# Finer interleaving of the layer 1 MoE-input normalisation on the Scalar engine and of the expert-output combine on the Vector engine

A Trainium2 kernel in raw Bass, reviewed for correctness before it was run.

## The reference

~~~python
import numpy as np
import jax
import jax.numpy as jnp
def _softmax(x, axis=-1):
    return jax.nn.softmax(x, axis=axis)
def _gelu(x):
    return jax.nn.gelu(x, approximate=True)
def _silu(x):
    return jax.nn.silu(x)
def _sigmoid(x):
    return jax.nn.sigmoid(x)
def _layernorm(x, axis=-1, eps=1e-05):
    m = jnp.mean(x, axis=axis, keepdims=True)
    v = jnp.var(x, axis=axis, keepdims=True)
    return (x - m) / jnp.sqrt(v + eps)
def _scatter_add(tgt, idx, src, axis=0):
    return tgt.at[idx].add(src)
def _segment_sum(src, seg, n):
    return jax.ops.segment_sum(src, seg, n)
kernel_name = 'mk_adaln_d2_jaxref_r8_a4f2d6'
def setup_inputs(seed: int=0):
    np.random.seed(seed)
    _w = jnp.asarray
    def _L0_attn_setup():
        import jax, jax.numpy as jnp
        import numpy as np
        D_MODEL = 128
        HEADS = 16
        SCALE = float(np.sqrt(D_MODEL / HEADS))
        key = jax.random.key(seed)
        ks = jax.random.split(key, 5)
        B, S, D = (4, 256, D_MODEL)
        q = jax.random.normal(ks[0], (B, S, D), dtype=jnp.float32)
        init = 0.02
        wq = jax.random.normal(ks[1], (D, D), dtype=jnp.float32) * init
        wk = jax.random.normal(ks[2], (D, D), dtype=jnp.float32) * init
        wv = jax.random.normal(ks[3], (D, D), dtype=jnp.float32) * init
        wo = jax.random.normal(ks[4], (D, D), dtype=jnp.float32) * init
        return {'q': q, 'wq': wq, 'wk': wk, 'wv': wv, 'wo': wo}
    _L0_attn_in = _L0_attn_setup()
    def _L0_ffn_setup():
        import jax, jax.numpy as jnp
        import numpy as np
        from jax import lax
        LOKAL_GRUP = 7
        TOP_K = 2
        EPS = 1e-08
        CACHE_BONUS = 0.1
        def _route(tokens, uzman_embeddings, onbellek_durumu):
            sim = tokens @ uzman_embeddings.T
            _, local_idx = lax.top_k(sim, LOKAL_GRUP)
            t_norm = tokens / (jnp.linalg.norm(tokens, axis=-1, keepdims=True) + EPS)
            e_norm = uzman_embeddings / (jnp.linalg.norm(uzman_embeddings, axis=-1, keepdims=True) + EPS)
            local_embs = e_norm[local_idx]
            scores = jnp.einsum('nld,nd->nl', local_embs, t_norm)
            scores = scores + CACHE_BONUS * onbellek_durumu[local_idx]
            top_scores, top_local = lax.top_k(scores, TOP_K)
            global_idx = jnp.take_along_axis(local_idx, top_local, axis=1)
            weights = jax.nn.softmax(top_scores, axis=-1)
            return (global_idx, lax.stop_gradient(weights))
        key = jax.random.key(seed)
        ks = jax.random.split(key, 6)
        B, S, D, E, H = (2, 256, 128, 8, 512)
        return {'x': jax.random.normal(ks[0], (B, S, D), jnp.float32), 'uzman_embeddings': jax.random.normal(ks[1], (E, D), jnp.float32) * 0.01, 'W1': jax.random.normal(ks[2], (E, D, H), jnp.float32) * 0.02, 'b1': jax.random.normal(ks[3], (E, H), jnp.float32) * 0.02, 'W2': jax.random.normal(ks[4], (E, H, D), jnp.float32) * 0.02, 'b2': jax.random.normal(ks[5], (E, D), jnp.float32) * 0.02, 'onbellek_durumu': jnp.ones((E,), jnp.float32)}
    _L0_ffn_in = _L0_ffn_setup()
    _L0_c = _w((lambda *s: np.random.randn(*s).astype(np.float32) * 0.05)(8, 128))
    _L0_wmod = _w((lambda *s: np.random.randn(*s).astype(np.float32) * 0.05)(128, 6 * 128) * 128 ** (-0.5))
    def _L1_attn_setup():
        import jax, jax.numpy as jnp
        import numpy as np
        DIM = 128
        key = jax.random.key(seed)
        kx, kw = jax.random.split(key)
        x = jax.random.normal(kx, (4, 256, DIM), dtype=jnp.float32)
        W_qkv = jax.random.normal(kw, (3 * DIM, DIM), dtype=jnp.float32) * DIM ** (-0.5)
        return {'x': x, 'W_qkv': W_qkv}
    _L1_attn_in = _L1_attn_setup()
    def _L1_ffn_setup():
        import jax, jax.numpy as jnp
        import numpy as np
        E, D, H = (8, 128, 512)
        B, S = (4, 512)
        TEMPERATURE = 1.0
        key = jax.random.key(seed)
        ks = jax.random.split(key, 7)
        sc = 0.02
        return {'x': jax.random.normal(ks[0], (B, S, D), dtype=jnp.float32), 'W1': jax.random.normal(ks[1], (E, D, H), dtype=jnp.float32) * sc, 'b1': jax.random.normal(ks[2], (E, H), dtype=jnp.float32) * sc, 'W2': jax.random.normal(ks[3], (E, H, D), dtype=jnp.float32) * sc, 'b2': jax.random.normal(ks[4], (E, D), dtype=jnp.float32) * sc, 'Wr': jax.random.normal(ks[5], (D, E), dtype=jnp.float32) * sc, 'br': jax.random.normal(ks[6], (E,), dtype=jnp.float32) * sc}
    _L1_ffn_in = _L1_ffn_setup()
    _L1_c = _w((lambda *s: np.random.randn(*s).astype(np.float32) * 0.05)(8, 128))
    _L1_wmod = _w((lambda *s: np.random.randn(*s).astype(np.float32) * 0.05)(128, 6 * 128) * 128 ** (-0.5))
    _d = {'L0_attn_q': _L0_attn_in['q'], 'L0_attn_wq': _L0_attn_in['wq'], 'L0_attn_wk': _L0_attn_in['wk'], 'L0_attn_wv': _L0_attn_in['wv'], 'L0_attn_wo': _L0_attn_in['wo'], 'L0_ffn_uzman_embeddings': _L0_ffn_in['uzman_embeddings'], 'L0_ffn_W1': _L0_ffn_in['W1'], 'L0_ffn_b1': _L0_ffn_in['b1'], 'L0_ffn_W2': _L0_ffn_in['W2'], 'L0_ffn_b2': _L0_ffn_in['b2'], 'L0_ffn_onbellek_durumu': _L0_ffn_in['onbellek_durumu'], 'L0_c': _L0_c, 'L0_wmod': _L0_wmod, 'L1_attn_W_qkv': _L1_attn_in['W_qkv'], 'L1_ffn_W1': _L1_ffn_in['W1'], 'L1_ffn_b1': _L1_ffn_in['b1'], 'L1_ffn_W2': _L1_ffn_in['W2'], 'L1_ffn_b2': _L1_ffn_in['b2'], 'L1_ffn_Wr': _L1_ffn_in['Wr'], 'L1_ffn_br': _L1_ffn_in['br'], 'L1_c': _L1_c, 'L1_wmod': _L1_wmod}
    _x0 = _d['L0_attn_q']
    _d['L0_attn_q'] = jax.random.normal(jax.random.fold_in(jax.random.key(seed), 1), (8, 512, 128), dtype=_x0.dtype)
    del _x0
    return _d
def reference(L0_attn_q, L0_attn_wq, L0_attn_wk, L0_attn_wv, L0_attn_wo, L0_ffn_uzman_embeddings, L0_ffn_W1, L0_ffn_b1, L0_ffn_W2, L0_ffn_b2, L0_ffn_onbellek_durumu, L0_c, L0_wmod, L1_attn_W_qkv, L1_ffn_W1, L1_ffn_b1, L1_ffn_W2, L1_ffn_b2, L1_ffn_Wr, L1_ffn_br, L1_c, L1_wmod):
    def _L0_attn_ref(q, wq, wk, wv, wo):
        import jax, jax.numpy as jnp
        import numpy as np
        D_MODEL = 128
        HEADS = 16
        SCALE = float(np.sqrt(D_MODEL / HEADS))
        B, S, D = q.shape
        Q = jnp.einsum('bsd,ed->bse', q, wq)
        K = jnp.einsum('bsd,ed->bse', q, wk)
        V = jnp.einsum('bsd,ed->bse', q, wv)
        scores = jnp.einsum('bqe,bke->bqk', Q, K) / SCALE
        attn = jax.nn.softmax(scores, axis=-1)
        out = jnp.einsum('bqk,bke->bqe', attn, V)
        out = jnp.transpose(out, (0, 2, 1)).reshape(B, S, D)
        return jnp.einsum('bsd,ed->bse', out, wo)
    def _L0_ffn_ref(x, uzman_embeddings, W1, b1, W2, b2, onbellek_durumu):
        import jax, jax.numpy as jnp
        import numpy as np
        from jax import lax
        LOKAL_GRUP = 7
        TOP_K = 2
        EPS = 1e-08
        CACHE_BONUS = 0.1
        def _route(tokens, uzman_embeddings, onbellek_durumu):
            sim = tokens @ uzman_embeddings.T
            _, local_idx = lax.top_k(sim, LOKAL_GRUP)
            t_norm = tokens / (jnp.linalg.norm(tokens, axis=-1, keepdims=True) + EPS)
            e_norm = uzman_embeddings / (jnp.linalg.norm(uzman_embeddings, axis=-1, keepdims=True) + EPS)
            local_embs = e_norm[local_idx]
            scores = jnp.einsum('nld,nd->nl', local_embs, t_norm)
            scores = scores + CACHE_BONUS * onbellek_durumu[local_idx]
            top_scores, top_local = lax.top_k(scores, TOP_K)
            global_idx = jnp.take_along_axis(local_idx, top_local, axis=1)
            weights = jax.nn.softmax(top_scores, axis=-1)
            return (global_idx, lax.stop_gradient(weights))
        B, S, D = x.shape
        tokens = x.reshape(-1, D)
        global_idx, weights = _route(tokens, uzman_embeddings, onbellek_durumu)
        h = jnp.einsum('nd,edh->enh', tokens, W1) + b1[:, None, :]
        h = jax.nn.gelu(h, approximate=False)
        out_all = jnp.einsum('enh,ehd->end', h, W2) + b2[:, None, :]
        N = tokens.shape[0]
        out_sel = out_all[global_idx, jnp.arange(N)[:, None]]
        out = jnp.sum(weights[..., None] * out_sel, axis=1)
        return out.reshape(B, S, D)
    def _L1_attn_ref(x, W_qkv):
        import jax, jax.numpy as jnp
        import numpy as np
        DIM = 128
        qkv = jnp.einsum('bnd,ed->bne', x, W_qkv)
        B, N, _ = qkv.shape
        qkv = qkv.reshape(B, N, 3, DIM).transpose(2, 0, 1, 3)
        q, k, v = (qkv[0], qkv[1], qkv[2])
        scale = DIM ** (-0.5)
        attn = jnp.einsum('bnd,bmd->bnm', q * scale, k)
        attn = jax.nn.softmax(attn, axis=-1)
        out = jnp.einsum('bnm,bmd->bnd', attn, v)
        return out
    def _L1_ffn_ref(x, W1, b1, W2, b2, Wr, br):
        import jax, jax.numpy as jnp
        import numpy as np
        E, D, H = (8, 128, 512)
        B, S = (4, 512)
        TEMPERATURE = 1.0
        routing_logits = (x @ Wr + br) / TEMPERATURE
        routing_probs = jax.nn.softmax(routing_logits, axis=-1)
        indices = jnp.argmax(routing_probs, axis=-1)
        out = jnp.zeros_like(x)
        num_experts = W1.shape[0]
        for i in range(num_experts):
            mask = (indices == i).astype(x.dtype)[..., None]
            xi = x * mask
            h = jax.nn.relu(xi @ W1[i] + b1[i])
            out = out + (h @ W2[i] + b2[i])
        return out
    x = L0_attn_q
    mod = (_silu(L0_c) @ L0_wmod).reshape(L0_c.shape[0], 6, 1, -1)
    sa, ca, ga, sb, cb, gb = (mod[:, 0], mod[:, 1], mod[:, 2], mod[:, 3], mod[:, 4], mod[:, 5])
    ga = (2 * (ga >= 0) - 1) * jnp.maximum(jnp.abs(ga), 0.25)
    gb = (2 * (gb >= 0) - 1) * jnp.maximum(jnp.abs(gb), 0.25)
    h = _layernorm(x, axis=-1) * (1 + ca) + sa
    x = x + ga * _L0_attn_ref(h, L0_attn_wq, L0_attn_wk, L0_attn_wv, L0_attn_wo)
    h = _layernorm(x, axis=-1) * (1 + cb) + sb
    x = x + gb * _L0_ffn_ref(h, L0_ffn_uzman_embeddings, L0_ffn_W1, L0_ffn_b1, L0_ffn_W2, L0_ffn_b2, L0_ffn_onbellek_durumu)
    mod = (_silu(L1_c) @ L1_wmod).reshape(L1_c.shape[0], 6, 1, -1)
    sa, ca, ga, sb, cb, gb = (mod[:, 0], mod[:, 1], mod[:, 2], mod[:, 3], mod[:, 4], mod[:, 5])
    ga = (2 * (ga >= 0) - 1) * jnp.maximum(jnp.abs(ga), 0.25)
    gb = (2 * (gb >= 0) - 1) * jnp.maximum(jnp.abs(gb), 0.25)
    h = _layernorm(x, axis=-1) * (1 + ca) + sa
    x = x + ga * _L1_attn_ref(h, L1_attn_W_qkv)
    h = _layernorm(x, axis=-1) * (1 + cb) + sb
    x = x + gb * _L1_ffn_ref(h, L1_ffn_W1, L1_ffn_b1, L1_ffn_W2, L1_ffn_b2, L1_ffn_Wr, L1_ffn_br)
    return x
_drawn_inputs = setup_inputs
def setup_inputs(seed=0):
    import zlib
    import numpy as np
    out = dict(_drawn_inputs(seed))
    spreads = {'L0_ffn_onbellek_durumu': (1.0, 0.6)}
    factors = {'L0_attn_wq': 8.0,
     'L0_attn_wk': 8.0,
     'L0_attn_wv': 8.0,
     'L0_attn_wo': 8.0,
     'L0_ffn_uzman_embeddings': 6.397,
     'L0_ffn_W1': 5.97,
     'L0_ffn_b1': 8.0,
     'L0_ffn_W2': 5.9,
     'L0_ffn_b2': 8.0,
     'L0_c': 5.555,
     'L0_wmod': 5.404,
     'L1_ffn_W1': 3.796,
     'L1_ffn_b1': 8.0,
     'L1_ffn_W2': 3.089,
     'L1_ffn_b2': 3.906,
     'L1_ffn_Wr': 3.449,
     'L1_ffn_br': 8.0}
    for name, (base, spread) in spreads.items():
        noise = np.random.default_rng([zlib.crc32(name.encode()), seed]).standard_normal(out[name].shape)
        drawn = base * np.exp(spread * noise) if base else spread * noise
        out[name] = jnp.asarray(drawn.astype(out[name].dtype))
    for name, factor in factors.items():
        out[name] = (out[name] * factor).astype(out[name].dtype)
    return out
~~~

## The kernel before

This version passed the check below.

Parts that the change does not touch are left out, as marked.

~~~python
from contextlib import ExitStack
import concourse.bass as bass
from concourse import mybir
P = 128
F32 = mybir.dt.float32
BF16 = mybir.dt.bfloat16
I32 = mybir.dt.int32
ALU = mybir.AluOpType
ACT = mybir.ActivationFunctionType
AX = mybir.AxisListType
NB = 8
S = 512
D = 128
J = S // P
E = 8
HID = 512
HC = HID // P
TOPK = [2, 1]
NR = [2 * E, E]
GROUPS = [(3, 5), (4, 4)]
FIRST = [(0, n) for n, _ in GROUPS]
GT = [[J * n for n in group] for group in GROUPS]
NC = [[TOPK[L] * n for n in GT[L]] for L in (0, 1)]
NT = [[c + E for c in NC[L]] for L in (0, 1)]
ALL = [sum(n) for n in NT]
MAX_GT, MAX_NC, MAX_NT = [max(max(a) for a in x) for x in (GT, NC, NT)]
RING = 8
LEAD = [3, 2]
BIAS = 4
ROUTE_AT = [[(1, 2), (1, 3), (2, 0), (2, 1), (2, 3), (3, 0), (3, 0), (3, 1)],
            [(1, 0), (1, 0), (1, 1), (1, 1), (1, 3), (2, 0), (2, 0), (2, 0)]]
RANKS_AT = [(2, 2), (1, 2)]
SP, PE, Activation, DVE = (mybir.EngineType.SP, mybir.EngineType.PE, mybir.EngineType.Activation, mybir.EngineType.DVE)
LN_EPS = 1e-5
NORM_EPS = 1e-8
CACHE_BONUS = 0.1
BIG = 3.0e38
MAGIC = 0x5F3759DF
def adaln_kernel(nc, L0_attn_q, L0_attn_wq, L0_attn_wk, L0_attn_wv, L0_attn_wo,
# ... lines 40 to 44 left out
    C_D, WMOD_D = [L0_c, L1_c], [L0_wmod, L1_wmod]
    SCALE = [(D / 16) ** -0.5, D ** -0.5]
    xs_d = [nc.dram_tensor(f"xs_scratch{g}", (max(NT[0][g], NT[1][g]) * P, D), F32, kind="Internal").ap() for g in (0, 1)]
    ys_d = [[nc.dram_tensor(f"ys_scratch{L}{g}", (NT[L][g] * P, D), F32, kind="Internal").ap() for g in (0, 1)]
            for L in (0, 1)]
    mod_d = [nc.dram_tensor(f"mod_scratch{L}", (NB, 4 * D), F32, kind="Internal").ap() for L in (0, 1)]
    b2_d = nc.dram_tensor("b2_scratch", (1, E * D), F32, kind="Internal").ap()
    ctx = ExitStack()
    with ctx:
        def sb(name, shape, dt=F32):
            return ctx.enter_context(nc.sbuf_tensor(name, shape, dt))
        def sem(name):
            return ctx.enter_context(nc.semaphore(name))
        def sem2(name):
            return [sem(f"{name}_{L}") for L in (0, 1)]
        ps_a = ctx.enter_context(nc.psum_tensor("ps_a", [P, 512], F32))
        ps_b = ctx.enter_context(nc.psum_tensor("ps_b", [P, 512], F32))
        ps_s = ctx.enter_context(nc.psum_tensor("ps_s", [P, 2, 512], F32))
        ps_p = ctx.enter_context(nc.psum_tensor("ps_p", [P, 2, 512], F32))
        ps_o = ctx.enter_context(nc.psum_tensor("ps_o", [P, 2, 512], F32))
        X = sb("X", [P, NB * J, D])
# ... lines 66 to 68 left out
        MB = sb("MB", [P, NB, 3, D])
        GBB = [sb(f"GBB_{L}", [P, NB, D]) for L in (0, 1)]
        H = sb("H", [P, NB * J, D])
# ... lines 72 to 75 left out
        V = sb("V", [P, 2, J, D])
# ... lines 77 to 87 left out
        A = [sb(f"A_{L}", [P, D]) for L in (0, 1)]
        WvT = [sb(f"WvT_{L}", [P, D]) for L in (0, 1)]
        woT = sb("woT", [P, D])
        WG = sb("WG", [P, J, D])
        RW = [sb(f"RW_{L}", [P, NR[L]]) for L in (0, 1)]
# ... lines 93 to 118 left out
        M = sb("M", [P, E * MAX_NC])
# ... lines 120 to 223 left out
        def _(sp):
# ... lines 225 to 298 left out
            for L in (0, 1):
                for q in range(NB - 1):
                    keep(L, q)
                NG, NQ = NT[L][0] // 4, ALL[L] // 4
# ... lines 303 to 337 left out
        def _(pe):
# ... lines 339 to 437 left out
            def ranks(L, g):
                n = E * NC[L][g]
                pe.wait_ge(m_ready, 2 * L + g + 1)
                if g == 0:
                    pe.wait_ge(r_ready[L], BIAS + FIRST[L][1] + 1 - L)
                    pe.wait_ge(gT_ready[L], BIAS + FIRST[L][1] + RANKS_AT[L][0] + 2)
                    if L == 0:
                        pe.wait_ge(y_add, BIAS + FIRST[0][1] + 2)
                    before, total = ps_b[:, 0:n], ps_b[:, n:2 * n]
                else:
# ... lines 448 to 511 left out
            for L in (0, 1):
                NG, NQ = NT[L][0] // 4, ALL[L] // 4
# ... lines 514 to 538 left out
                def last_post():
                    pe.wait_ge(xT_ready[L], BIAS + 3)
                    post_tr(L, NB - 1)
                    pe.wait_ge(hT2_ready[L], BIAS + NB)
                quad(L, 0, [last_post, lambda: router(L, NB - 1)])
                quad(L, 1, [lambda: None, lambda: None, lambda: None, lambda: ranks(L, 1)])
                quad(L, 2)
                if L == 0:
                    pe.wait_ge(rank_read, 2)
                    for q, part in enumerate((lambda: setup_products(1), lambda: setup_mods(1), lambda: setup_rest(1))):
                        quad(0, 3 + q)
                        part()
                with pe.Fori(3 + 3 * (1 - L), NG, 1) as q:
                    quad(L, q)
                pe.wait_ge(route_done, 2 * L + 2)
                if L == 0:
                    Q = NQ - GROUPS[0][0] - 2
# ... lines 556 to 558 left out
                    constant_rows()
                with pe.Fori(Q + 1 if L == 0 else NG, NQ - 1, 1) as q:
                    quad(L, q)
                quad(L, NQ - 1, last=True)
# ... lines 563 to 565 left out
        def _(pool):
# ... lines 567 to 586 left out
            for L in (0, 1):
# ... lines 588 to 590 left out
                last.then_inc(consts, 1)
            def normalise(L, b):
                u = b % 2
                pool.wait_ge(ln1_ready[L], BIAS + b + 1)
# ... lines 595 to 603 left out
            def scatter(L, grp):
                pool.wait_ge(route_done, 2 * L + grp + 1)
                for u in (0, 1):
                    pool.wait_ge(hkeep[L][u], 16 + 16 * ((FIRST[L][grp] + GROUPS[L][grp] + 1 - u) // 2))
                if L == 0 and grp == 0:
                    pool.wait_ge(xs_zero, 32)
                for c in range(NC[L][grp]):
                    g.indirect_dma_start(out=xs_d[grp], out_offset=bass.IndirectOffsetOnAxis(ap=slot[:, grp, c:c + 1], axis=0),
                                         in_=H[:, FIRST[L][grp] * J + c % GT[L][grp], :], in_offset=None).then_inc(scat[L][grp], 16)
            def gather(L, t):
                grp = int(t >= GT[L][0])
                if t >= RING:
                    pool.wait_ge(rows_used[L], (t - RING) // J + 1)
                for k in range(TOPK[L]):
                    c = t - FIRST[L][grp] * J + k * GT[L][grp]
                    g.indirect_dma_start(out=yg[:, t % RING, k, :], out_offset=None, in_=ys_d[L][grp],
                                         in_offset=bass.IndirectOffsetOnAxis(ap=slot[:, grp, c:c + 1], axis=0)).then_inc(gat[t % RING], 16)
            def stored_rows(L, grp):
                for h in (0, 1):
                    pool.wait_ge(st[L][h], 16 + 16 * (sum(NT[L][0:grp + 1]) // 4))
            pool.wait_ge(in_x[0], 16)
            normalise(0, 0)
            normalise(0, 1)
            for L in (0, 1):
                if L == 1:
                    normalise(1, 0)
                    normalise(1, 1)
                    pool.wait_ge(mod_in[1], 32)
                    scale_weights(1, 0)
# ... lines 633 to 636 left out
                for b in range(NB):
                    left = range(NB * J)[GT[0][0] + b * J + J:][:J] if L == 1 else ()
                    for t in left[:2]:
                        gather(0, t)
                    if b + 2 < NB:
                        normalise(L, b + 2)
                    if L == 0 and b == 0:
                        pool.wait_ge(mod_in[0], 32)
# ... lines 645 to 651 left out
                    for t in left[2:]:
                        gather(0, t)
                    if b == FIRST[L][1] + 2 + (L == 0):
                        scatter(L, 0)
                scatter(L, 1)
# ... lines 657 to 667 left out
                if L == 1:
                    stored_rows(1, 1)
                    for c in range(GT[1][1]):
                        g.indirect_dma_start(out=H[:, c, :], out_offset=None, in_=ys_d[1][1],
                                             in_offset=bass.IndirectOffsetOnAxis(ap=slot[:, 1, c:c + 1], axis=0)).then_inc(gat_end[c], 16)
        @block.scalar
        def _(act):
# ... lines 675 to 681 left out
            def head_h(L, b):
                act.wait_ge(h_tr[L], BIAS + b + 1)
                src = ps_a[:, :].rearrange("p (j t) -> p j t", j=J)
                dst = hT[:, b % 2, :].rearrange("p (t j) -> p j t", j=J) if L == 0 else hT[:, b % 2, :].rearrange("p (j t) -> p j t", j=J)
                fn(dst, src, ACT.Identity, bias=saT[L][:, b:b + 1], scale=caT[L][:, b:b + 1]).then_inc(hT_ready[L], 1)
            def head_g(L, b):
# ... lines 688 to 695 left out
                k = n % 8
                fn(prob[:, n % 2, :], ps_s[:, n % 2, :], ACT.Exp, bias=negm[:, k:k + 1],
                   accum_out=rowsum[:, k:k + 1]).then_inc(exp_done[L], 1)
            def prob_out(L, n):
                act.wait_ge(pt_mm[L], BIAS + n + 1)
                act.wait_ge(pv_mm[L], BIAS + n - 1)
                evac(probT[:, n % 2, :, :], ps_p[:, n % 2, :].rearrange("p (c q) -> p c q", c=J)).then_inc(pt_ready[L], 1)
            def attn_out(n):
                act.wait_ge(pv_mm[0], BIAS + n + 1)
                act.wait_ge(rinv_ready[0], BIAS + n + 1)
                if n % J == 0:
                    act.wait_ge(y_mm, BIAS + n // J)
                k = n % 8
                fn(On[:, n % J, :], ps_o[:, n % 2, 0:D], ACT.Copy, scale=rinv[:, k:k + 1]).then_inc(o_done[0], 1)
            def post(L, q):
                act.wait_ge(p_tr[L], BIAS + q + 1)
                act.wait_ge(r_mm[L], BIAS + q)
                evac(hT2[:, :], ps_a[:, :]).then_inc(hT2_ready[L], 1)
            def normalise(q):
                act.wait_ge(ln2_ready, q + 1)
                act.wait_ge(p_tr[1], BIAS + q - 1)
                act.wait_ge(hkeep[1][q % 2], 16 + 16 * (q // 2))
                for j in range(J):
                    last = fn(Hc[:, q % 2, j, :], X[:, q * J + j, :], ACT.Identity,
                              bias=nb[:, 0, q + 4, j:j + 1], scale=rdev[:, 0, q + 4, j:j + 1])
                last.then_inc(hn_ready, 1)
            def scale_rows(b):
                if b >= 1:
                    act.wait_ge(rows_used[0], b)
                    act.wait_ge(comb_done[0], BIAS + b)
                else:
                    act.wait_ge(weights_ready, 1)
                if b == FIRST[0][1]:
                    act.wait_ge(weights_ready, 2)
                for j in range(J):
                    t = b * J + j
                    act.wait_ge(gat[t % RING], gathered(0, t))
                    last = fn(acc[:, j, :], yg[:, t % RING, 0, :], ACT.Copy, scale=weight[:, 0, t:t + 1])
                last.then_inc(scaled, 1)
            def squares(q):
                act.wait_ge(hc_ready[0], BIAS + q + 1)
# ... lines 737 to 739 left out
            def body(L, b):
                for j in range(J):
                    n = 4 * b + j
                    prob_out(L, n)
                    if L == 0 and b == FIRST[0][1] + 2 and j == 3:
                        top2_exp(0)
                    if j == 0 and b >= 2:
                        post(L, b - 2)
                    if n + 2 < NB * J:
                        exps(L, n + 2)
                    if j == 0 and b + 1 < NB:
                        head_g(L, b + 1)
                    if L == 0 and j == 0 and b >= 2:
                        squares(b - 2)
                    if L == 0 and n >= 1:
                        attn_out(n - 1)
                    if j == 1 and b + 1 < NB:
                        head_v(L, b + 1)
                    if L == 1 and j == 1 and b + FIRST[0][1] < NB:
                        scale_rows(b + FIRST[0][1])
                    if L == 1 and j == 2 and b >= 1:
                        normalise(b - 1)
                    if j == 3 and b + 2 < NB:
                        head_h(L, b + 2)
            def x_out(L, q, r):
                act.wait_ge(xt_mm[L], BIAS + q * 4 + (r + 1))
                act.wait_ge(up_mm[L], BIAS + q * 4 + (r - 1))
                evac(xT[:, r % 2, :], ps_a[:, 0:P]).then_inc(xT_ready[L], 1)
            def hidden(L, q, r, e):
                act.wait_ge(up_mm[L], BIAS + q * 4 + (r + 1))
                act.wait_ge(dn_mm[L], BIAS + q * 4 + (r - 1))
                for c in range(HC):
                    last = fn(hTm[:, r % 2, c, :], ps_s[:, r % 2, c * P:(c + 1) * P], ACT.Gelu if L == 0 else ACT.Relu,
                              bias=b1T[L][:, bass.ds(e * HC + c, 1)])
                last.then_inc(hTm_ready[L], 1)
            def quad(L, q, between=(), last=False):
                e = experts(Activation, q)
                for r in range(4):
                    hidden(L, q, r, e[r])
                    if not (last and r >= 2):
# ... lines 780 to 792 left out
            for L in (0, 1):
# ... lines 794 to 811 left out
                x_out(L, 0, 1)
                quad(L, 0, [lambda: post(L, NB - 1), lambda: squares(NB - 1) if L == 0 else None])
                quad(L, 1)
                quad(L, 2, [lambda: top2_exp(1)] if L == 0 else ())
                NG, NQ = NT[L][0] // 4, ALL[L] // 4
                with act.Fori(3, NG, 1) as q:
                    quad(L, q)
                act.wait_ge(route_done, 2 * L + 2)
                if L == 0:
                    CQ = NQ - 2 * GROUPS[0][0] - 1
                    with act.Fori(NG, CQ, 1) as q:
                        quad(0, q)
                    for b in range(GROUPS[0][0]):
                        quad(0, CQ + b, [lambda: scale_rows(b)])
                with act.Fori(CQ + GROUPS[0][0] if L == 0 else NG, NQ - 1, 1) as q:
                    quad(L, q)
                quad(L, NQ - 1, last=True)
        @block.vector
        def _(dve):
# ... lines 831 to 837 left out
            def rsqrt(x, y, t, out_, step):
                step(v.tensor_scalar(y.bitcast(I32), x.bitcast(I32), -0.5, float(MAGIC), ALU.mult, ALU.add))
                for k in range(3):
                    step(v.tensor_tensor(t, y, y, ALU.mult))
                    step(v.scalar_tensor_tensor(t, t, -0.5, x, ALU.mult, ALU.mult))
                    step(v.scalar_tensor_tensor(out_ if k == 2 else y, t, 1.5, y, ALU.add, ALU.mult))
            def silu(L):
                dve.wait_ge(s_act, L + 1)
                link(v.tensor_scalar(silu_c[:, 0, :], silu_c[:, 0, :], 1.0, None, ALU.add))
                link(v.reciprocal(silu_c[:, 1, :], silu_c[:, 0, :]))
                v.tensor_tensor(silu_c[:, 2, :], crow[:, 0, :], silu_c[:, 1, :], ALU.mult).then_inc(s_dve, 1)
            def products_out(L):
                dve.wait_ge(s_pe, 4 * L + 1)
                v.tensor_copy(scT[:, :], ps_p[:, 1, D:D + NB])
                v.tensor_scalar(A[L][:, :], ps_p[:, 0, 0:D], SCALE[L], None, ALU.mult)
                v.tensor_copy(WvT[L][:, :], ps_p[:, 1, 0:D]).then_inc(s_dve, 1)
            def mod_columns(L):
                dve.wait_ge(s_pe, 4 * L + 2)
                v.tensor_scalar(caT[L][:, :], ps_p[:, 1, D + NB:D + 2 * NB], 1.0, None, ALU.add)
                v.tensor_copy(saT[L][:, :], ps_p[:, 1, D + 2 * NB:D + 3 * NB]).then_inc(s_dve, 1)
            def mod_rows(L, half):
                rows = [ps_o[0:NB, 1, :], ps_p[0:NB, 0, :]][L]
                if half == 0:
                    dve.wait_ge(s_pe, 4 * L + 3)
                    if L == 1:
                        dve.wait_ge(mod_out[0], 16)
                    v.tensor_scalar(crow[:, 1, :], rows[:, 2 * D:3 * D], 1.0, None, ALU.add)
                    v.tensor_copy(crow[:, 2, :], rows[:, D:2 * D])
                m, src = ((0, rows[:, 0:D]), (3, rows[:, 3 * D:4 * D]))[half]
                link(v.tensor_copy(crow[:, m, :], src))
                link(v.scalar_tensor_tensor(gate[:, 0, :], crow[:, m, :], -1.0, crow[:, m, :], ALU.mult, ALU.max))
                link(v.tensor_scalar(gate[:, 0, :], gate[:, 0, :], 0.25, None, ALU.max))
                link(v.tensor_scalar(gate[:, 1, :], crow[:, m, :], 0.0, 2.0, ALU.is_ge, ALU.mult))
                last = v.scalar_tensor_tensor(crow[:, m, :], gate[:, 1, :], -1.0, gate[:, 0, :], ALU.add, ALU.mult)
                if half == 0:
                    link(last)
                else:
                    last.then_inc(rows_ready, 1)
                    dve.wait_ge(rows_ready, L + 1)
            def expert_norms():
# ... lines 878 to 881 left out
                link(v.tensor_tensor(nte[:, 4:5], nte[:, 3:4], nte[:, 0:1], ALU.mult))
                link(v.tensor_scalar(nte[:, 5:6], nte[:, 4:5], NORM_EPS, None, ALU.add))
                link(v.reciprocal(nte[:, 6:7], nte[:, 5:6]))
                v.tensor_scalar(erow[:, 1, :], erow[:, 0, :], nte[:, 6:7], None, ALU.mult).then_inc(s_dve, 1)
            def rest_out(L):
                dve.wait_ge(s_pe, 4 * L + 4)
                k = 2 * D + E * HC
                if L == 0:
                    v.tensor_copy(woT[:, :], ps_p[:, 1, 3 * D:4 * D])
                    v.tensor_copy(RW[0][:, :], ps_p[:, 1, k:k + 2 * E])
                else:
                    v.tensor_scalar(relu_b1[:, :], ps_p[:, 1, 2 * D:k], 0.0, None, ALU.max)
                v.tensor_copy(b1T[L][:, :], ps_p[:, 1, 2 * D:k]).then_inc(s_dve, 1 + L)
            def constant_rows(part):
                b2, r = B2[1][0:1, :, :], ps_p[0:1, :, :].rearrange("p a (e d) -> p (a e) d", d=D)
                if part == 0:
                    dve.wait_ge(s_pe, 9)
                    link(v.tensor_reduce(rrow[:, 0, :], r.rearrange("p e d -> p d e"), AX.X, ALU.add))
                elif part == 1:
                    dve.wait_ge(in_small[1], 16 * 4)
                    link(v.tensor_reduce(rrow[:, 1, :], b2.rearrange("p e d -> p d e"), AX.X, ALU.add))
                    link(v.tensor_tensor(rrow[:, 0, :], rrow[:, 0, :], rrow[:, 1, :], ALU.add))
                else:
                    v.tensor_tensor(b2, rrow[:, 0:1, :].to_broadcast([1, E, D]), r, ALU.subtract).then_inc(rows_ready, 1)
            def tile(ap, n):
# ... lines 907 to 914 left out
            def ln1_stats(L, b):
                if L == 0:
                    dve.wait_ge(in_x[b], 16)
                else:
                    dve.wait_ge(comb_done[0], BIAS + b + 1)
                mean_var(1, b, b - LEAD[L])
            def ln2_stats(L, q):
                dve.wait_ge(*((y_add, BIAS + q + 1) if L == 0 else (o_done[1], BIAS + 4 * q + 4)))
                mean_var(0, q, q + 1)
            def deviations(L, body, ln2, ln1, norm):
                c = body + 3
                for kind, there in ((0, ln2), (1, ln1)):
                    if there:
                        link(v.tensor_scalar(var[:, kind, c, :], mv[:, kind, c, :, 1], LN_EPS, None, ALU.add))
                if norm:
                    dve.wait_ge(sq_ready, BIAS + body - 1)
                kinds = slice([k for k in (0, 1, 2) if (ln2, ln1, norm)[k]][0], 3 if norm else 2 if ln1 else 1)
                rsqrt(var[:, kinds, c, :], newton[:, 0, kinds, :], newton[:, 1, kinds, :], rdev[:, kinds, c, :], link)
                for kind, there, ready in ((0, ln2 and L == 1, ln2_ready), (1, ln1, ln1_ready[L])):
# ... lines 934 to 939 left out
            def moe_input(L, q):
                if L == 0 and q == 0:
                    dve.wait_ge(mod_in[0], 32)
                u = q % 2
                if L == 0 or q == NB - 1:
                    dve.wait_ge(p_tr[L], BIAS + q - 1)
                    if L == 0:
                        dve.wait_ge(sq_ready, BIAS + q - 1)
                    dve.wait_ge(hkeep[L][u], 16 + 16 * (q // 2))
                    for j in range(J):
                        last = v.scalar_tensor_tensor(Hc[:, u, j, :], X[:, q * J + j, :], mv[:, 0, q + 4, j, 0:1], MB[:, q, 1, :],
                                                      ALU.subtract, ALU.mult)
                    link(last)
                    for j in range(J):
                        last = v.scalar_tensor_tensor(Hc[:, u, j, :], Hc[:, u, j, :], rdev[:, 0, q + 4, j:j + 1], MB[:, q, 2, :],
                                                      ALU.mult, ALU.add)
                    last.then_inc(hc_ready[L], 1)
                    return
                dve.wait_ge(hn_ready, q + 1)
                h = Hc[:, u, :, :]
                link(v.tensor_tensor(h, h, MB[:, q, 1, :].unsqueeze(1).to_broadcast([P, J, D]), ALU.mult))
                v.tensor_tensor(h, h, MB[:, q, 2, :].unsqueeze(1).to_broadcast([P, J, D]), ALU.add).then_inc(hc_ready[L], 1)
            def row_max(L, n):
                dve.wait_ge(s_mm[L], BIAS + n + 1)
                k = n % 8
                v.tensor_reduce(negm[:, k:k + 1], ps_s[:, n % 2, :], AX.X, ALU.max, negate=True).then_inc(negm_ready[L], 1)
            def row_scale(L, n):
                dve.wait_ge(exp_done[L], BIAS + n + 1)
                k = n % 8
                v.reciprocal(rinv[:, k:k + 1], rowsum[:, k:k + 1]).then_inc(rinv_ready[L], 1)
            def attn_out(n):
                dve.wait_ge(pv_mm[1], BIAS + n + 1)
                dve.wait_ge(rinv_ready[1], BIAS + n + 1)
                k = n % 8
                v.scalar_tensor_tensor(X[:, n, :], ps_o[:, n % 2, 0:D], rinv[:, k:k + 1], X[:, n, :],
                                       ALU.mult, ALU.add).then_inc(o_done[1], 1)
            def y_out(b):
# ... lines 977 to 979 left out
            def router_out(L, q):
                dve.wait_ge(r_mm[L], BIAS + q + 1)
                v.tensor_copy(sims[:, q * J:(q + 1) * J, 0:NR[L]],
                              ps_b[:, 0:J * NR[L]].rearrange("p (j e) -> p j e", j=J)).then_inc(r_ready[L], 1)
            def combine(L, b, part):
                T = slice(b * J, (b + 1) * J)
                ring = slice(b * J % RING, b * J % RING + J)
                gb = GBB[L][:, b, :].unsqueeze(1).to_broadcast([P, J, D])
                if part == 0 and L == 0:
                    dve.wait_ge(scaled, b + 1)
                    for j in range(J):
                        last = v.scalar_tensor_tensor(acc[:, j, :], yg[:, b * J % RING + j, 1, :],
                                                      weight[:, 1, b * J + j:b * J + j + 1], acc[:, j, :], ALU.mult, ALU.add)
                    last.then_inc(rows_used[0], 1)
                elif part == 0:
                    for j in range(J):
                        dve.wait_ge(gat[(b * J + j) % RING], gathered(1, b * J + j))
                    v.tensor_tensor(acc[:, :, :], yg[:, ring, 0, :], gb, ALU.mult).then_inc(rows_used[1], 1)
                else:
                    dve.wait_ge(rows_used[L], b + 1)
                    if L == 0:
                        link(v.tensor_tensor(acc[:, :, :], acc[:, :, :], gb, ALU.mult))
                    v.tensor_tensor(X[:, T, :], X[:, T, :], acc[:, :, :], ALU.add).then_inc(comb_done[L], 1)
            def route(L, g, part):
                n, C = GT[L][g], NC[L][g]
                N = E * C
                T = slice(FIRST[L][g] * J, FIRST[L][g] * J + n)
                done = FIRST[L][g] + GROUPS[L][g]
                three = [P, n, E]
                Mv = M[:, 0:N].rearrange("p (e c) -> p c e", e=E)
                sc, tmp = score[:, 0:n, :], rtmp[:, 0:n, :]
                def r_(k):
                    return row[:, k, 0:n]
                def over_e(x):
                    return x.unsqueeze(2).to_broadcast(three)
                def over_t(x):
                    return x.unsqueeze(1).to_broadcast(three)
                def best(k, to):
                    link(v.tensor_reduce(r_(to), sc, AX.X, ALU.max))
                    link(v.tensor_tensor(tmp, sc, over_e(r_(to)), ALU.is_equal))
                    link(v.tensor_tensor(tmp, tmp, over_t(rev8[:, :]), ALU.mult))
                    link(v.tensor_reduce(r_(1), tmp, AX.X, ALU.max))
                    link(v.tensor_tensor(Mv[:, k * n:(k + 1) * n, :], over_t(rev8[:, :]), over_e(r_(1)), ALU.is_equal))
                if part == 0 and L == 0:
                    if g == 1:
                        deviations(0, NB + 1, False, False, True)
                    cols = slice(FIRST[0][g] + 5, done + 5)
                    ss, rs = [x[:, 2, cols, :].rearrange("p b j -> p (b j)") for x in (var, rdev)]
                    link(v.tensor_tensor(r_(3), ss, rs, ALU.mult))
                    link(v.tensor_scalar(r_(3), r_(3), NORM_EPS, None, ALU.add))
                    link(v.reciprocal(r_(2), r_(3)))
                elif part == 1 and L == 0:
                    dve.wait_ge(r_ready[0], BIAS + done)
                    raw, cosn = sims[:, T, 0:E], sims[:, T, E:2 * E]
# ... lines 1034 to 1040 left out
                    link(v.scalar_tensor_tensor(sc, tmp, -BIG, sc, ALU.mult, ALU.add))
                elif part == 1:
                    dve.wait_ge(r_ready[1], BIAS + done)
                    link(v.tensor_tensor(sc, sims[:, T, 0:E], over_t(brB[:, :]), ALU.add))
                elif part == 2:
                    best(0, 2)
                elif part == 3:
                    if L == 0:
                        link(v.scalar_tensor_tensor(sc, Mv[:, 0:n, :], -BIG, sc, ALU.mult, ALU.add))
                        best(1, 3)
                        v.tensor_tensor(r_(4), r_(3), r_(2), ALU.subtract).then_inc(gap_ready, 1)
                    v.tensor_copy(Mb[:, 0:N], M[:, 0:N]).then_inc(m_ready, 1)
                elif part == 4:
                    dve.wait_ge(rank_mm, 2 * L + g + 1)
                    before, total = (ps_b[:, 0:N], ps_b[:, N:2 * N]) if g == 0 else (ps_p[:, 0, 0:N], ps_p[:, 1, 0:N])
                    link(v.tensor_copy(tot[:, 0:N], total))
                    link(v.tensor_tensor_scan(cum[:, 0:N], run[L][g][:, :], tot[:, 0:N], 0.0, ALU.mult, ALU.add))
                    link(v.tensor_tensor(tot[:, 0:N], cum[:, 0:N], tot[:, 0:N], ALU.subtract))
                    v.tensor_tensor(tot[:, 0:N], tot[:, 0:N], before, ALU.add).then_inc(rank_read, 1)
                    dve.wait_ge(rank_read, 2 * L + g + 1)
                elif part == 5:
                    n_e = cum[:, 0:N].rearrange("p (e c) -> p e c", e=E)[:, :, C - 1:C]
                    cnt = cmpt[:, 0:n, :].rearrange("p t e -> p (t e)").rearrange("p (e t) -> p e t", e=E)
# ... lines 1064 to 1067 left out
                    link(v.tensor_tensor(exs[:, 2, :], exs[:, 1, :], exs[:, 0, :], ALU.subtract))
                    link(v.tensor_scalar(exs[:, 2, :], exs[:, 2, :], float(P), None, ALU.mult))
                    tv = tot[:, 0:N].rearrange("p (e c) -> p e c", e=E)
                    link(v.tensor_tensor(tv, tv, exs[:, 2, :].unsqueeze(2).to_broadcast([P, E, C]), ALU.add))
                    link(v.tensor_tensor(tot[:, 0:N], tot[:, 0:N], M[:, 0:N], ALU.mult))
                    link(v.tensor_reduce(slotf[:, 0:C], tot[:, 0:N].rearrange("p (e c) -> p c e", e=E), AX.X, ALU.add))
                    link(v.tensor_copy(slot[:, g, 0:C], slotf[:, 0:C]))
                elif part == 6:
                    w, first = NT[L][g], sum(NT[L][0:g])
                    link(v.tensor_tensor(cmpt[:, 0:w, :], exs[:, 1, :].unsqueeze(1).to_broadcast([P, w, E]),
                                         iotaT[:, 0:w].unsqueeze(2).to_broadcast([P, w, E]), ALU.is_le))
                    link(v.tensor_reduce(eidf[:, 0:w], cmpt[:, 0:w, :], AX.X, ALU.add))
                    v.tensor_scalar(eid[:, first:first + w], eidf[:, 0:w], float(E - 1), None, ALU.min).then_inc(route_done, 1)
                    dve.wait_ge(route_done, 2 * L + g + 1)
                elif part == 7 and L == 0:
                    dve.wait_ge(gap_exp, g + 1)
                    link(v.tensor_scalar(r_(6), r_(5), 1.0, None, ALU.add))
                    link(v.reciprocal(weight[:, 0, T], r_(6)))
                    v.tensor_tensor(weight[:, 1, T], weight[:, 0, T], r_(5), ALU.mult).then_inc(weights_ready, 1)
            def body(L, b):
                after = 1 - L
                for j in range(J):
                    n = 4 * b + j
                    row_scale(L, n)
                    if n + 2 < NB * J:
                        row_max(L, n + 2)
                    if L == 1 and n >= 1:
                        attn_out(n - 1)
                    if j == 0 and b >= 2:
                        router_out(L, b - 2)
                    with_ln1 = b + LEAD[L] < NB and (L == 0 or b + LEAD[1] >= FIRST[0][1])
                    if j == 0 and with_ln1:
                        ln1_stats(L, b + LEAD[L])
                    if j == after and b >= 1:
                        if L == 0:
                            y_out(b - 1)
                        ln2_stats(L, b - 1)
                    if j == after + 1 and (b >= 1 or with_ln1):
                        deviations(L, b, b >= 1, with_ln1, L == 0 and b >= 2)
                    if L == 1 and j >= 2 and b + FIRST[0][1] < NB:
                        combine(0, b + FIRST[0][1], j - 2)
                    if L == 1 and j == 3 and b >= 1:
                        moe_input(1, b - 1)
                    if L == 0 and j == 3 and b >= 1:
                        moe_input(0, b - 1)
                    for part, at in enumerate(ROUTE_AT[L]):
                        if (b - FIRST[L][1], j) == at:
                            route(L, 0, part)
            def expert_out(L, q, r, e):
                dve.wait_ge(dn_mm[L], BIAS + q * 4 + (r + 1))
                if r % 2 == 0:
                    dve.wait_ge(st[L][r // 2], 16 + q * 16)
                v.tensor_tensor(yt[:, r, :], ps_o[:, r % 2, 0:D], tile(B2[L], e), ALU.add).then_inc(y_ready[L], 1)
            def quad(L, q, between=()):
                e = experts(DVE, q)
                for r in range(4):
                    expert_out(L, q, r, e[r])
                    if r < len(between):
                        between[r]()
# ... lines 1127 to 1134 left out
            for L in (0, 1):
                NQ = ALL[L] // 4
                CQ = NQ - GROUPS[L][0] - 1 if L == 1 else NQ - 2 * GROUPS[0][0] - 1
# ... lines 1138 to 1149 left out
                    y_out(NB - 1)
                ln2_stats(L, NB - 1)
                deviations(L, NB, True, False, L == 0)
                moe_input(L, NB - 1)
                dve.wait_ge(in_moe[L], 16 * in_moe_all[L])
                if L == 1:
                    dve.wait_ge(b2_in, 16)
                quad(L, 0, [lambda: None, lambda: None, lambda: (router_out(L, NB - 1), route(L, 1, 0)), lambda: route(L, 1, 1)])
                quad(L, 1, [lambda: route(L, 1, 2), lambda: route(L, 1, 3)])
                quad(L, 2, [lambda: route(L, 1, 4), lambda: (route(L, 1, 5), route(L, 1, 6)), lambda: None, lambda: route(L, 1, 7)])
                if L == 0:
                    quad(0, 3, [lambda: silu(1)])
                    quad(0, 4, [lambda: products_out(1)])
                    quad(0, 5, [lambda: mod_columns(1), lambda: mod_rows(1, 0), lambda: mod_rows(1, 1)])
                    quad(0, 6, [lambda: rest_out(1)])
                with dve.Fori(3 + 4 * (1 - L), CQ, 1) as q:
                    quad(L, q)
                for b in range(GROUPS[L][0]):
                    quad(L, CQ + b, [lambda: None, lambda: combine(L, b, 0), lambda: combine(L, b, 1)])
                if L == 0:
                    quad(0, CQ + GROUPS[0][0], [lambda k=k: constant_rows(k) for k in (0, 1, 2)])
                    for b in range(GROUPS[0][0]):
                        quad(0, NQ - GROUPS[0][0] + b, [lambda: ln1_stats(1, b),
                                                        lambda: deviations(1, b - LEAD[1], False, True, False)])
                    dve.wait_ge(mod_in[1], 32)
                else:
                    quad(1, NQ - 1)
            for c in range(GT[1][1]):
                b, t = FIRST[1][1] + c // J, FIRST[1][1] * J + c
                dve.wait_ge(gat_end[c], 16)
                link(v.tensor_tensor(H[:, c, :], H[:, c, :], GBB[1][:, b, :], ALU.mult))
                last = v.tensor_tensor(X[:, t, :], X[:, t, :], H[:, c, :], ALU.add)
                if c % J == J - 1:
                    last.then_inc(comb_done[1], 1)
_INS = ['L0_attn_q', 'L0_attn_wq', 'L0_attn_wk', 'L0_attn_wv', 'L0_attn_wo', 'L0_ffn_uzman_embeddings', 'L0_ffn_W1',
        'L0_ffn_b1', 'L0_ffn_W2', 'L0_ffn_b2', 'L0_ffn_onbellek_durumu', 'L0_c', 'L0_wmod', 'L1_attn_W_qkv', 'L1_ffn_W1',
        'L1_ffn_b1', 'L1_ffn_W2', 'L1_ffn_b2', 'L1_ffn_Wr', 'L1_ffn_br', 'L1_c', 'L1_wmod']
_OUTS = [((8, 512, 128), 'float32')]
def kernel(**inputs):
# ... lines 1189 to 1194 left out
    for name in _INS:
        a = _np.ascontiguousarray(inputs[name])
        arrays[f"in_{name}_dram"] = a
        args.append(nc.dram_tensor(f"in_{name}_dram", a.shape, _mybir.dt.from_np(a.dtype), kind="ExternalInput").ap())
    for i, (shape, dtype) in enumerate(_OUTS):
        dt = _mybir.dt.from_np(_np.dtype(dtype))
        args.append(nc.dram_tensor(f"out_{i}_dram", shape, dt, kind="ExternalOutput").ap())
# ... lines 1202 to 1205 left out
~~~

## The change

The change spreads two bursts of work more evenly across the attention and expert pipelines. The Scalar engine's normalisation of a batch for the second layer's MoE input is cut into two halves, issued in consecutive attention steps, and the Vector engine waits for both. The Vector engine's combine is cut into three parts: the weighted sum, the gate multiply and the residual add. In the expert loop each part sits after a different tile, and in the attention loop the gate multiply moves one step earlier.

~~~diff
--- before.py
+++ after.py
@@ -710,13 +710,13 @@
             def post(L, q):
                 act.wait_ge(p_tr[L], BIAS + q + 1)
                 act.wait_ge(r_mm[L], BIAS + q)
                 evac(hT2[:, :], ps_a[:, :]).then_inc(hT2_ready[L], 1)
-            def normalise(q):
+            def normalise(q, half):
                 act.wait_ge(ln2_ready, q + 1)
                 act.wait_ge(p_tr[1], BIAS + q - 1)
                 act.wait_ge(hkeep[1][q % 2], 16 + 16 * (q // 2))
-                for j in range(J):
+                for j in (2 * half, 2 * half + 1):
                     last = fn(Hc[:, q % 2, j, :], X[:, q * J + j, :], ACT.Identity,
                               bias=nb[:, 0, q + 4, j:j + 1], scale=rdev[:, 0, q + 4, j:j + 1])
                 last.then_inc(hn_ready, 1)
             def scale_rows(b):
@@ -756,10 +756,10 @@
                     if j == 1 and b + 1 < NB:
                         head_v(L, b + 1)
                     if L == 1 and j == 1 and b + FIRST[0][1] < NB:
                         scale_rows(b + FIRST[0][1])
-                    if L == 1 and j == 2 and b >= 1:
-                        normalise(b - 1)
+                    if L == 1 and j >= 2 and b >= 1:
+                        normalise(b - 1, j - 2)
                     if j == 3 and b + 2 < NB:
                         head_h(L, b + 2)
             def x_out(L, q, r):
                 act.wait_ge(xt_mm[L], BIAS + q * 4 + (r + 1))
@@ -954,9 +954,9 @@
                         last = v.scalar_tensor_tensor(Hc[:, u, j, :], Hc[:, u, j, :], rdev[:, 0, q + 4, j:j + 1], MB[:, q, 2, :],
                                                       ALU.mult, ALU.add)
                     last.then_inc(hc_ready[L], 1)
                     return
-                dve.wait_ge(hn_ready, q + 1)
+                dve.wait_ge(hn_ready, 2 * q + 2)
                 h = Hc[:, u, :, :]
                 link(v.tensor_tensor(h, h, MB[:, q, 1, :].unsqueeze(1).to_broadcast([P, J, D]), ALU.mult))
                 v.tensor_tensor(h, h, MB[:, q, 2, :].unsqueeze(1).to_broadcast([P, J, D]), ALU.add).then_inc(hc_ready[L], 1)
             def row_max(L, n):
@@ -994,12 +994,13 @@
                 elif part == 0:
                     for j in range(J):
                         dve.wait_ge(gat[(b * J + j) % RING], gathered(1, b * J + j))
                     v.tensor_tensor(acc[:, :, :], yg[:, ring, 0, :], gb, ALU.mult).then_inc(rows_used[1], 1)
-                else:
+                elif part == 1:
                     dve.wait_ge(rows_used[L], b + 1)
                     if L == 0:
                         link(v.tensor_tensor(acc[:, :, :], acc[:, :, :], gb, ALU.mult))
+                else:
                     v.tensor_tensor(X[:, T, :], X[:, T, :], acc[:, :, :], ALU.add).then_inc(comb_done[L], 1)
             def route(L, g, part):
                 n, C = GT[L][g], NC[L][g]
                 N = E * C
@@ -1104,9 +1105,10 @@
                         ln2_stats(L, b - 1)
                     if j == after + 1 and (b >= 1 or with_ln1):
                         deviations(L, b, b >= 1, with_ln1, L == 0 and b >= 2)
                     if L == 1 and j >= 2 and b + FIRST[0][1] < NB:
-                        combine(0, b + FIRST[0][1], j - 2)
+                        for part in ((0, 1), (2,))[j - 2]:
+                            combine(0, b + FIRST[0][1], part)
                     if L == 1 and j == 3 and b >= 1:
                         moe_input(1, b - 1)
                     if L == 0 and j == 3 and b >= 1:
                         moe_input(0, b - 1)
@@ -1164,9 +1166,9 @@
                     quad(0, 6, [lambda: rest_out(1)])
                 with dve.Fori(3 + 4 * (1 - L), CQ, 1) as q:
                     quad(L, q)
                 for b in range(GROUPS[L][0]):
-                    quad(L, CQ + b, [lambda: None, lambda: combine(L, b, 0), lambda: combine(L, b, 1)])
+                    quad(L, CQ + b, [lambda: None] + [lambda k=k: combine(L, b, k) for k in (0, 1, 2)])
                 if L == 0:
                     quad(0, CQ + GROUPS[0][0], [lambda k=k: constant_rows(k) for k in (0, 1, 2)])
                     for b in range(GROUPS[0][0]):
                         quad(0, NQ - GROUPS[0][0] + b, [lambda: ln1_stats(1, b),
~~~

## The check

The check is the build for the chip, then a run in the instruction-level simulator with its race detector on. The run must end, and the outputs must be finite and agree with the reference within bounds. The ways it can end:

A. it passes
B. a data race: two accesses to the same memory (SBUF, PSUM or DRAM) that nothing orders, a PSUM bank conflict among them
C. a semaphore race: a wait that different increments can meet, or an increment or clear that is not ordered with a wait and can change what the wait sees
D. deadlock or hang: instructions wait on each other for ever, whether the build finds the cycle, the simulator stops, or the run times out
E. NaN or inf turns up in an output or on the way
F. wrong values: finite, but they differ from the reference by more than the check allows
G. a read of memory that was never written or still holds another tile's data, or an access out of bounds
H. the build refuses the kernel: no space, an operand or instruction that the hardware rules do not allow, or a check of the builder such as low-precision accumulation
I. the chip stops the program with an error

## The review, before the run

**`hn_ready` counts.** `normalise(q, half)` runs at `j >= 2` with `half = j - 2`, so batch q = b-1 gets one increment at j=2 and one at j=3. Bodies b=1..7 cover q=0..6, which gives 14 increments, all from the Scalar engine in order. `moe_input(1, q)` waits `2 * q + 2`: 2 for q=0, 14 for q=6. Batch 7 takes the Vector path and does not use the semaphore. Each half increments on its second tile, and the halves cover j = 0,1 and 2,3, so all four rows are written.

**Later reads by the second half.** It reads `X[:, q*J+j]`, `nb[:, 0, q+4]` and `rdev[:, 0, q+4]` one step later than before.
- Body b writes statistics column `c = body + 3`, which equals q+4, so no later layer 1 body overwrites it.
- At j=3 the Vector engine writes `X[:, 4b+2]` in `attn_out` and batch b+3 in `combine`. Neither is batch b-1.
- `Hc[:, q % 2]` keeps its guards on `p_tr[1]` and `hkeep[1]`, and both halves issue them.

**Deadlock through the second half.** This place deserves the least trust, because `moe_input(1, b-1)` at the Vector engine's j=3 now waits for work in the Scalar engine's own j=3.
- The Scalar engine first runs `prob_out(4b+3)` and `exps(4b+5)`. The latter needs `row_max(4b+5)`, which the Vector engine issues at the top of step 4b+3, before `moe_input`.
- The remaining risk is PE blocking on `hc_ready` before it has issued the transposes and scores those two calls need. `ps_a` is a single buffer, and the Scalar engine reads it as `head_h(b+2)` at j=3 and then `post(b-1)` at j=0 of the next body. PE must therefore write the post transpose after `head_h(b+2)`, which already follows `prob_out` and `exps`.
- For b=6 and 7 there is no `head_h`, so this relies on PE keeping the same position in its body. The left-out PE lines would have to break the pattern to hang.

**Combine coverage.** Layer 0 batches 0..2 run in quads CQ..CQ+2 with k=0,1,2. Batches 3..7 run in bodies 0..4, with parts (0,1) at j=2 and part 2 at j=3. Layer 1 batches 0..3 run in quads, and the rest in the tail loop. `quad` calls `between[r]` for r < 4, so the fourth entry runs. `lambda k=k` binds k, and b and L are used before they change.

**Order on `acc`.** The Trainium skill's Vector engine page says program order alone does not make a same-engine read-after-write safe.
- Part 1 waits `rows_used[L] >= b+1` after part 0.
- In layer 0 the multiply is wrapped in `link` before the add.
- In layer 1 part 1 only waits, and the add in part 2 follows on the same queue, so the wait still covers it.
- The Scalar engine's next write of `acc` waits `comb_done[0] >= BIAS + b`, which is still incremented by the add, the last reader.

**Later `comb_done` in the quads.** It moves from after tile 2 to after tile 3.
- `scale_rows(b)` comes after `hidden(CQ+b, 0)` and now needs `expert_out(CQ+b-1, 3)`, hence the down product of that tile.
- Its input `hidden(CQ+b-1, 3)` was issued earlier on the Scalar engine. Its `ps_o` half was freed by `expert_out(CQ+b-1, 1)`. No cycle forms.
- `expert_out` at r=3 has no `st` wait, so an output store waiting on `comb_done[1]` cannot block it that way.
- `ln1_stats(1, b)` runs in quads NQ-3..NQ-1, after CQ+2 = NQ-5.

**Gather ring.** `rows_used` still increments in part 0, so reuse of `yg` is unchanged.

**Numerics and shapes.** The operations and their order on each element are the same, with no new buffer or dtype. The loop variable `part` in `body` is rebound by the later `enumerate`.

A 93%, B 2%, C 0.5%, D 3%, E 0.2%, F 0.7%, G 0.2%, H 0.3%, I 0.1%.
Forecast: A

## The result

The version failed with a data race.

~~~text
RaceCondition: Single-core race (core 0)
WRITE(acc) without proper synchronization with prior op READ(acc) which is DVE instruction #1182, but this WRITE is only synchronized with DVE instructions through #1181.
Prior Instruction I-12539 : DVE TensorTensor out=[dt.float32@X_set:[[4096, 128], [1, 512]]] in=[dt.float32@X_set:[[4096, 128], [1, 512]], dt.float32@acc_set:[[512, 128], [1, 512]]] op=AluOpType.add  update:S[comb_done_1]++1
Current Instruction I-12570 : DVE TensorTensor wait:S[gat_7]>=144 out=[dt.float32@acc_set:[[512, 128], [1, 512]]] in=[dt.float32@yg_set+1024:[[2048, 128], [256, 4], [1, 128]], dt.float32@GBB_1_set+128:[[1024, 128], [0, 4], [1, 128]]] op=AluOpType.mult  update:S[rows_used_1]++1
~~~

## The repair

A later version passed the same check. Against the failing version:

~~~diff
--- before.py
+++ after.py
@@ -986,18 +986,19 @@
                 ring = slice(b * J % RING, b * J % RING + J)
                 gb = GBB[L][:, b, :].unsqueeze(1).to_broadcast([P, J, D])
                 if part == 0 and L == 0:
                     dve.wait_ge(scaled, b + 1)
                     for j in range(J):
                         last = v.scalar_tensor_tensor(acc[:, j, :], yg[:, b * J % RING + j, 1, :],
                                                       weight[:, 1, b * J + j:b * J + j + 1], acc[:, j, :], ALU.mult, ALU.add)
                     last.then_inc(rows_used[0], 1)
                 elif part == 0:
+                    dve.wait_ge(comb_done[1], BIAS + b)
                     for j in range(J):
                         dve.wait_ge(gat[(b * J + j) % RING], gathered(1, b * J + j))
                     v.tensor_tensor(acc[:, :, :], yg[:, ring, 0, :], gb, ALU.mult).then_inc(rows_used[1], 1)
                 elif part == 1:
                     dve.wait_ge(rows_used[L], b + 1)
                     if L == 0:
                         link(v.tensor_tensor(acc[:, :, :], acc[:, :, :], gb, ALU.mult))
                 else:
                     v.tensor_tensor(X[:, T, :], X[:, T, :], acc[:, :, :], ALU.add).then_inc(comb_done[L], 1)
~~~

## Why

**The two instructions.** Both are on the Vector engine, in layer 1's combine, and they use the single buffer `acc`.
- The prior one is the residual add of part 2. It reads `acc` and increments `comb_done[1]`. Its `X` operand has no offset, so it belongs to batch 0, in quad CQ.
- The current one is the gate multiply of part 0, which overwrites `acc`. `GBB_1_set+128` is one step of D=128, so b=1. `yg_set+1024` agrees: ring slot 4, at 2·128 elements per slot. It runs in quad CQ+1, after the second tile.

**What should order them.** In layer 1, part 0 waits only on `gat`. The gathers for b=1 are t=4..7. These are below RING=8, so `gather` puts no `rows_used` wait in front of them. Nothing on that path follows the add. `rows_used[1]` comes from part 0 itself, so it says nothing about the add that follows.

**Why the version before passed.** No explicit wait covered this pair there either. Cover came by accident from the expert pipeline.
- `expert_out` reads `ps_o[:, r % 2, 0:D]` and increments `y_ready`.
- The down product for tile 1 of quad q+1 reuses the half that tile 3 of quad q read. `expert_out(q+1, 1)` waits on `dn_mm` for that product. By then the Vector engine is known to have finished through `expert_out(q, 3)`.
- In the old list the add sat after tile 2, ahead of `expert_out(q, 3)`, so this chain included it.

**What the change did.** The new list `[lambda: None] + [lambda k=k: combine(L, b, k) for k in (0, 1, 2)]` puts the add after tile 3, one instruction past the end of that chain. In layer 1, part 1 is only a wait. The Vector instruction just before the add is therefore `expert_out(CQ, 3)`. That matches the message: the add is #1182 and the write is synchronised through #1181. The next waits that could reach past the add belong to tile 2 of quad CQ+1, after the multiply.

The PE lines with the `y_ready` wait are left out. That link is inferred from the two `ps_o` halves and from the message's numbers.

**Why layer 0 is safe.** Part 0 there waits `scaled`, and the Scalar engine's `scale_rows(b)` waits `comb_done[0]` at `BIAS + b` before it writes `acc`. That carries the previous add into the next part 0 wherever the add is placed.

**The repair.** It adds one line, `dve.wait_ge(comb_done[1], BIAS + b)`, at the head of layer 1's part 0. For b=1 it needs the increment that batch 0's add makes on completion, so the read of `acc` is finished before the overwrite. This is a real ordering, and a cure. It cannot block for ever, because the increments it needs come from earlier instructions of the same queue. For b=0 it asks only for the starting value, on the assumption that `comb_done[1]` starts at BIAS like its fellows.

The repair touches nothing else. The halved `normalise`, the `2 * q + 2` wait and the regrouped combine in `body` stay and pass, so they were not at fault.

**Not settled.** Batches 2 and 3 have the same gap: their gathers wait at most for part 0 of batch b-2. The run stopped at b=1, so those trips were not run.

## On a chip

Harm is unlikely: two `expert_out` instructions lie between the add and the overwriting multiply in the same in-order Vector queue. The Trainium skill's Vector engine page measured stale data only for a read right after a write, and found that one intervening Vector instruction removed it; it gives no figure for a write after a read and no guarantee, and nothing was run on a chip. The explicit wait is still what the code needs, since the safety otherwise rests on what happens to lie between.

## The review in hindsight

The miss is in "Order on `acc`". The review followed each batch from part 0 to part 2, and then named as the next writer "The Scalar engine's next write of `acc` waits `comb_done[0] >= BIAS + b`". That is true only in layer 0. In layer 1 the next writer is part 0 of batch b+1 on the Vector engine itself, and that pair, a write after a read, was never listed. The review applied the same-engine rule to reads after writes only.

The code showed it. The layer 1 branch `elif part == 0:` waits on `gat` alone, and `gather` waits for nothing below t=RING.

Under "Later `comb_done` in the quads" the review noticed the move of the add from after tile 2 to after tile 3. It asked only whether someone would now wait for ever, not which order between Vector instructions the old place had provided. The remark "no new buffer" was true but beside the point, because an old buffer had lost its cover.

The clearance of `normalise` and `hn_ready` was right, since the later version keeps both and passes.

## What to carry to other kernels

When an instruction moves past another that carries a semaphore, look for pairs that were ordered only through that semaphore's round trip, pairs on the same engine included. For each buffer used again, list the next writer separately for every branch or layer, and name the wait that proves the last reader has finished. A wait on the arrival of new input does not by itself show that the old contents have been read.
